# A change to a kernel

A Trainium2 kernel in raw Bass for eight cores. Each change is traced through the code before it is run; then its result is given, and at the end why.

## The inputs

From the reference program:

~~~python
kernel_name = 'mk_rec_standalone_d1_rec_r8_6b3016'
~~~

The reference program's inputs, by name, type and shape, before any split over the cores:

~~~text
r_x: float32 [512, 40, 64]
L0_rec_Wq0: float32 [128, 64]
L0_rec_Wk0: float32 [128, 64]
L0_rec_Wv0: float32 [128, 64]
L0_rec_Wr0: float32 [128, 64]
L0_rec_lnw0: float32 [128]
L0_rec_lnb0: float32 [128]
L0_rec_Wq1: float32 [128, 128]
L0_rec_Wk1: float32 [128, 128]
L0_rec_Wv1: float32 [128, 128]
L0_rec_Wr1: float32 [128, 128]
L0_rec_lnw1: float32 [128]
L0_rec_lnb1: float32 [128]
L0_rec_Wq2: float32 [128, 128]
L0_rec_Wk2: float32 [128, 128]
L0_rec_Wv2: float32 [128, 128]
L0_rec_Wr2: float32 [128, 128]
L0_rec_lnw2: float32 [128]
L0_rec_lnb2: float32 [128]
L0_rec_Wf: float32 [1, 5120]
L0_rec_bf: float32 [1]
~~~

## The kernel

This version passes the check below. Parts that the changes do not touch are left out, as marked.

~~~python
import concourse.bass as bass
from concourse import mybir
from contextlib import ExitStack
CORES = 8
B, F, E0, D, H, HD, LAYERS = 512, 40, 64, 128, 2, 64, 3
SAMPLES = B // CORES
Q, K, V, R = range(4)
SPT = 3
P = SPT * F
ROWS = -(-SAMPLES // SPT)
TILES = 4
STREAM_TILES = [3, 4, 4, 4, 4, 3]
STREAMS = len(STREAM_TILES)
STREAM_START = [sum(STREAM_TILES[:s]) for s in range(STREAMS)]
assert sum(STREAM_TILES) == ROWS and max(STREAM_TILES) == TILES
SPG = SPT * TILES
TOK = TILES * P
TH = TILES * H
UNITS = STREAMS * LAYERS
LAYER_WEIGHTS = {0: 1, 2: 2}
SCORES_WEIGHTS = {1: 1, 3: 2}
READ_OUT_SLOT = 3
WIDE = 128
PAD = P - F
X_BUFS, PAD_BUFS, NORM_BUFS = 4, 2, 4
EPS = 1e-5
W_SCALE = 64.0
P_SCALE = 64.0
S_SCALE = 1.0 / HD ** 0.5 / W_SCALE
def build(nc, x, w0_qk, w0_vr, w12, ln, read_out, out):
    f32 = mybir.dt.float32
    f16 = mybir.dt.float16
    ALU = mybir.AluOpType
    ACT = mybir.ActivationFunctionType
    AX = mybir.AxisListType
    ctx = ExitStack()
    with ctx:
        def sb(name, shape, dt=f32):
            return ctx.enter_context(nc.sbuf_tensor(name, shape, dt))
        def pb(name, banks=1):
            return ctx.enter_context(nc.psum_tensor(name, [128, banks * 512], f32))
        def sem(name):
            return ctx.enter_context(nc.semaphore(name))
# ... lines 44 to 52 left out
        w12_in = sb("w12_in", [D, LAYERS - 1, 4, D])
        ln_in = sb("ln_in", [D, 2, LAYERS - 1])
        affine = sb("affine", [D, LAYERS - 1, D])
        w_qk = sb("w_qk", [D, 2, D])
        a_hi = sb("a_hi", [D, LAYERS, H, D], f16)
        a_lo = sb("a_lo", [D, LAYERS, H, D], f16)
        vr_hi = sb("vr_hi", [D, LAYERS, 2 * D], f16)
        vr_lo = sb("vr_lo", [D, LAYERS, 2 * D], f16)
        read_out_in = sb("read_out_in", [P, 3 * D + 1])
        wf_scaled = sb("wf_scaled", [P, D])
# ... lines 63 to 66 left out
        neg_bf = sb("neg_bf", [P, 1])
        x_t = sb("x_t", [2 * E0, ROWS * P])
        x0 = sb("x0", [2 * E0, STREAMS, TOK + WIDE - P], f16)
        x_hi = sb("x_hi", [D, X_BUFS, TOK + WIDE - P], f16)
        x_lo = sb("x_lo", [D, X_BUFS, TOK + WIDE - P], f16)
# ... lines 72 to 91 left out
        rstd = sb("rstd", [P, NORM_BUFS, TILES])
        normed = sb("normed", [P, STREAMS, TILES, D])
        weighed = sb("weighed", [P, 2, TILES, D])
        dot_terms = sb("dot_terms", [P, 2, TILES, D])
# ... lines 96 to 99 left out
        d_y = sb("d_y", [ROWS, SPT])
        y_out = sb("y_out", [ROWS, SPT])
        y_ps = pb("y_ps", H)
        vr_ps = pb("vr_ps", 2)
        pt_ps = pb("pt_ps", 2)
        s_ps, xt_ps = pb("s_ps"), pb("xt_ps")
        w_ps = xt_ps
        def a_view(l):
            if l == 0:
                return vr_ps[:].rearrange("p (h c) -> p h c", h=H)[:, :, 0:D]
            return w_ps[:, 0:H * D].rearrange("p (h d) -> p h d", h=H)
        w0_loaded = [sem("w0_qk_loaded"), sem("w0_vr_loaded")]
        x_loaded = [sem(f"x{s}_loaded") for s in range(3)]
        w12_loaded = sem("w12_loaded")
        ln_loaded = sem("ln_loaded")
        read_out_loaded = sem("read_out_loaded")
        warm_set = sem("warm_set")
        zeros_set = sem("zeros_set")
        masks_set = sem("masks_set")
        masks_built = sem("masks_built")
        x0_padded = sem("x0_padded")
        x_hi_padded = sem("x_hi_padded")
        x_lo_padded = sem("x_lo_padded")
        q_hi_zeroed = sem("q_hi_zeroed")
        q_lo_zeroed = sem("q_lo_zeroed")
        q_done = sem("q_done")
        pt_padded = sem("pt_padded")
        affine_built = sem("affine_built")
        qk_copied = sem("qk_copied")
        layer_weights_ready = sem("layer_weights_ready")
# ... lines 130 to 136 left out
        xt_ready = sem("xt_ready")
        x_hi_copied = sem("x_hi_copied")
        x0_lo_copied = sem("x0_lo_copied")
        x_lo_copied = sem("x_lo_copied")
        y_ready = sem("y_ready")
# ... lines 142 to 150 left out
        rsum_own_done = sem("rsum_own_done")
        probs_done = [sem("probs_a_done"), sem("probs_b_done")]
        pt_ready = [sem("pta_ready"), sem("ptb_ready")]
        pt_hi_copied = [sem("pta_hi_copied"), sem("ptb_hi_copied")]
# ... lines 155 to 177 left out
        def layer(k):
            return k // STREAMS
        def stream(k):
            return k % STREAMS
        def exists(k):
            return 0 <= k < UNITS
        def last_layer(k):
            return layer(k) == LAYERS - 1
        def tiles(k):
            return STREAM_TILES[stream(k)]
        def over_slots(slot):
            for k in range(-1, UNITS + 2):
                slot(k)
        def pe_subtracts(k):
            return 0 < k < STREAMS
        def at_once(k):
            return layer(k) > 0 and k < UNITS - 1
        def first_inputs(k):
            return [n for n in (2 * k + 2, 2 * k + 3) if 0 <= n < STREAMS]
        def to_normalise(k):
            return [n for n in (k - 3, k - 2) if exists(n) and (n < UNITS - 2) == (n == k - 3)]
        def dve_dots(k):
            return tiles(k) if k == UNITS - 1 else 2
        def to_sum(k):
            return [n for n in (k - 4,) if k < UNITS and exists(n) and last_layer(n)]
        def to_centre(k):
            return [n for n in (k - 4,) if k < UNITS and exists(n) and last_layer(n)]
        def x_lo_wait(engine, k):
            if layer(k) == 0:
                engine.wait_ge(x0_lo_copied, k + 1)
            else:
                engine.wait_ge(x_lo_copied, k - STREAMS + 1)
        def x_of(buf, k):
            return buf[:, k % (STREAMS if layer(k) == 0 else X_BUFS), :]
        def x_columns(buf, k):
            return x_of(buf, k)[:, 0:tiles(k) * P]
        def x_tile(buf, k, t):
            return x_of(buf, k)[:, t * P:t * P + WIDE]
        def q_columns(buf, k):
            n = tiles(k) * SPT
            return buf[:, k % PAD_BUFS, PAD:PAD + n * P].rearrange("p (n w) -> p n w", w=P)[:, :, 0:F]
        def q_window(buf, k, n):
            at = PAD + n * P - n % SPT * F
            return buf[:, k % PAD_BUFS, at:at + WIDE]
        def by_sample(ap, n):
            return ap.rearrange("p (n f) -> p n f", n=n)
        def pt_view(k):
            nt = tiles(k)
            return pt_ps[0:P, :].rearrange("p (h c) -> p h c", h=2)[:, :, 0:nt * P].rearrange("p h (a f) -> p h a f", f=P)
        def vr_banks(k):
            return y_ps if k == UNITS - 1 else vr_ps
        def vr_view(n, k):
            nt = tiles(k)
            return vr_banks(k)[0:P, :].rearrange("p (t n d) -> p t n d", n=2, d=D)[:, 0:nt, n, :]
        x_loads = ((0, 1), (1, 2), (2, STREAMS))
        @block.sync
        def _(sp):
            def load_x(i):
                first, end = x_loads[i]
                stop = STREAM_START[end] if end < STREAMS else ROWS
                cols = slice(STREAM_START[first] * P, stop * P)
                sp.dma_start(x_t[:, cols], x[:, cols]).then_inc(x_loaded[i], 16)
            sp.dma_start(w0_qk_in[:].rearrange("p n e -> p (n e)"), w0_qk).then_inc(w0_loaded[0], 16)
            load_x(1)
            sp.dma_start(w0_vr_in[:], w0_vr).then_inc(w0_loaded[1], 16)
            sp.dma_start(ln_in[:].rearrange("p a b -> p (a b)"), ln).then_inc(ln_loaded, 16)
            load_x(2)
            sp.dma_start(w12_in[:].rearrange("p l n d -> p (l n d)"), w12).then_inc(w12_loaded, 16)
            sp.dma_start(read_out_in[:], read_out).then_inc(read_out_loaded, 16)
            sp.wait_ge(out_ready, 1)
            sp.dma_start(out, y_out[:]).then_inc(out_written, 16)
            sp.wait_ge(out_written, 16)
        @block.gpsimd
        def _(pool):
            pool.memset(ident[:], 0.0).then_inc(masks_set, 1)
            pool.memset(in_sample[:], P_SCALE).then_inc(masks_set, 1)
            pool.memset(minus_half[:], -0.5).then_inc(masks_built, 1)
            pool.wait_ge(masks_set, 2)
            pool.affine_select(out=ident[:], in_=ident[:], compare_op=ALU.not_equal, fill=1.0, base=0,
                               pattern=[[-1, 128]], channel_multiplier=1).then_inc(masks_built, 1)
            pool.affine_select(out=in_sample[:], in_=in_sample[:], compare_op=ALU.is_ge, fill=0.0, base=0,
                               pattern=[[-F, SPT]], channel_multiplier=1).then_inc(masks_set, 1)
            pool.wait_ge(masks_set, 3)
            pool.affine_select(out=in_sample[:], in_=in_sample[:], compare_op=ALU.is_ge, fill=0.0, base=F - 1,
                               pattern=[[F, SPT]], channel_multiplier=-1).then_inc(masks_built, 1)
            pool.wait_ge(masks_built, 3)
            pool.affine_select(out=centred[:], in_=ident[:], compare_op=ALU.is_ge, fill=-1.0, base=D - 2,
                               pattern=[[0, 128]], channel_multiplier=-1).then_inc(masks_built, 1)
            pool.tensor_scalar(minus_ident[:], ident[:], -1.0, None, ALU.mult).then_inc(masks_built, 1)
            pool.memset(x_hi[:], 1.0).then_inc(x_hi_padded, 1)
            def copy_x0_lo(k):
                before, count = (None, (affine_built, 2 * (LAYERS - 1)), (x0_lo_copied, 2), (x0_lo_copied, 3),
                                 (probs_done[1], 1), (x0_lo_copied, 5))[k]
                pool.wait_ge(before, count)
                pool.wait_ge(x_hi_copied, k + 1)
                at = STREAM_START[k] * P
                own = x_columns(x0, k)[E0:]
                pool.tensor_tensor(own, x_t[E0:, at:at + tiles(k) * P], own, ALU.subtract).then_inc(x0_lo_copied, 1)
                pool.wait_ge(x0_lo_copied, k + 1)
            def affine_matrices():
                pool.wait_ge(ln_loaded, 16)
                pool.wait_ge(masks_built, 4)
                for l in range(LAYERS - 1):
                    pool.tensor_scalar(affine[:, l, 0:D - 1], centred[:, 0:D - 1], ln_in[:, 0, l:l + 1], None, ALU.mult)\
                        .then_inc(affine_built, 1)
                    pool.tensor_copy(affine[:, l, D - 1:D], ln_in[:, 1, l:l + 1]).then_inc(affine_built, 1)
            def read_out_weights():
                pool.wait_ge(read_out_loaded, 16)
                wf, lnw, lnb = (read_out_in[:, n * D:(n + 1) * D] for n in range(3))
                pool.tensor_tensor(wf_scaled[:], wf, lnw, ALU.mult).then_inc(wf_step, 1)
                pool.tensor_tensor(wf_bias[:], wf, lnb, ALU.mult).then_inc(wf_step, 1)
                pool.wait_ge(wf_step, 2)
                pool.tensor_scalar(neg_wf_bias[:], wf_bias[:], -1.0, None, ALU.mult).then_inc(wf_step, 1)
                pool.tensor_scalar(neg_bf[:], read_out_in[:, 3 * D:], -1.0, None, ALU.mult).then_inc(wf_step, 1)
            def own_inverses(k):
                th = tiles(k) * H
                pool.wait_ge(rsum_done, k + 1)
                pool.tensor_tensor(rsum_own[:, k % 2, 0:th, :],
                                   rsum[:, 0:th].rearrange("p (a b) -> p a b", b=1).to_broadcast([P, th, SPT]),
                                   in_sample[:].rearrange("p (a b) -> p a b", a=1).to_broadcast([P, th, SPT]),
                                   ALU.mult).then_inc(rsum_own_done, 1)
            def normalise(k):
                nt = tiles(k)
                for half in range(2):
                    own = slice(half * nt, (half + 1) * nt)
                    if exists(k - 1):
                        pool.wait_ge(pt_ready[half], k)
                    pool.tensor_tensor(probs[:, half * TILES:half * TILES + nt, :, :],
                                       expd[:, k % 2, own, :].rearrange("p a (s f) -> p a s f", s=1).to_broadcast([P, nt, SPT, F]),
                                       rsum_own[:, k % 2, own, :].rearrange("p a (s f) -> p a s f", f=1).to_broadcast([P, nt, SPT, F]),
                                       ALU.mult).then_inc(probs_done[half], 1)
            def inverse_deviation(k):
                nt = tiles(k)
                if exists(k - NORM_BUFS) and last_layer(k - NORM_BUFS):
                    pool.wait_ge(z_done, stream(k - NORM_BUFS) + 1)
                pool.wait_ge(var_eps_done, k + 1)
                pool.tensor_tensor(rstd[:, k % NORM_BUFS, 0:nt], var_eps[:, k % 2, 0:nt], minus_half[:, 0:nt], ALU.pow).then_inc(rstd_done, 1)
            def apply_norm(k):
                pool.wait_ge(neg_mean_done, k + 1)
                pool.wait_ge(rstd_done, k + 1)
                for t in range(tiles(k)):
                    ins = pool.tensor_scalar(normed[:, stream(k), t, :], o_sb[:, k % 2, t, :], neg_mean[:, k % 2, t:t + 1],
                                             rstd[:, k % NORM_BUFS, t:t + 1], ALU.add, ALU.mult)
                ins.then_inc(normed_done, 1)
            def weigh(k):
                of = slice(dve_dots(k), tiles(k))
                pool.wait_ge(relu_done, 2 * (k + 1))
                if stream(k) >= 2:
                    pool.wait_ge(dots_done, stream(k) - 1)
                pool.tensor_tensor(weighed[:, k % 2, of, :], o_sb[:, k % 2, of, :],
                                   wf_scaled[:].rearrange("p (a d) -> p a d", a=1).to_broadcast([P, tiles(k) - dve_dots(k), D]),
                                   ALU.mult).then_inc(weighed_done, 1)
            def slot(k):
                one = k - 1
                if k == -1:
                    affine_matrices()
                if k < 1:
                    for n in first_inputs(k):
                        if n > 0:
                            copy_x0_lo(n)
                if exists(one):
                    own_inverses(one)
                    pool.wait_ge(rsum_own_done, one + 1)
                    normalise(one)
                if k == 1:
                    for n in first_inputs(k):
                        copy_x0_lo(n)
                if k == READ_OUT_SLOT:
                    read_out_weights()
                for n in to_normalise(k):
                    if last_layer(n) and dve_dots(n) < tiles(n):
                        weigh(n)
                    inverse_deviation(n)
                    if not last_layer(n):
                        apply_norm(n)
            over_slots(slot)
        @block.scalar
        def _(act):
            first = slice(0, STREAM_TILES[0] * P)
            act.dma_start(x_t[0:E0, first], x[0:E0, first]).then_inc(x_loaded[0], 16)
            act.wait_ge(warm_set, 1)
            act.activation(warm[:], warm[:], ACT.Exp).then_inc(warm_set, 1)
            def copy_x_hi(k):
                cols = tiles(k) * P
                if layer(k) == 0:
                    act.wait_ge(x_loaded[[i for i, (a, b) in enumerate(x_loads) if a <= k < b][0]], 16)
                    at = STREAM_START[k] * P
                    parts = slice(0, E0) if k == 0 else slice(0, 2 * E0)
                    act.activation(x_columns(x0, k)[parts], x_t[parts, at:at + cols], ACT.Copy).then_inc(x_hi_copied, 1)
                else:
                    act.wait_ge(x_hi_padded, 1)
                    act.wait_ge(x_lo_padded, 1)
                    act.wait_ge(xt_ready, k - STREAMS + 1)
                    act.activation(x_columns(x_hi, k)[0:D - 1], xt_ps[0:D - 1, 0:cols], ACT.Copy).then_inc(x_hi_copied, 1)
            def spread(k):
                if k == 0:
                    act.wait_ge(q_hi_zeroed, 1)
                if k == STREAMS:
                    act.wait_ge(q_lo_zeroed, PAD_BUFS)
                if exists(k - PAD_BUFS):
                    act.wait_ge(scores_ready, k - PAD_BUFS + 1)
                x_lo_wait(act, k)
                for buf, q in ((x0, q_hi),) if layer(k) == 0 else ((x_hi, q_hi), (x_lo, q_lo)):
                    ins = act.activation(q_columns(q, k), by_sample(x_columns(buf, k), tiles(k) * SPT), ACT.Copy)
                ins.then_inc(q_done, 1)
            def a_high(l):
                act.wait_ge(a_ready, H * (l + 1))
                act.activation(a_hi[:, l, :, :], a_view(l), ACT.Copy, scale=W_SCALE).then_inc(a_hi_done, 1)
            def vr_weights_high(l):
                source = w0_vr_in[:] if l == 0 else w_ps[:, 2 * D:4 * D]
                if l == 0:
                    act.wait_ge(w0_loaded[1], 16)
                else:
                    act.wait_ge(layer_weights_ready, l)
                act.activation(vr_hi[:, l, :], source, ACT.Copy, scale=W_SCALE).then_inc(vr_hi_done, 1)
            def copy_qk(l):
                act.wait_ge(layer_weights_ready, l)
                act.activation(w_qk[:].rearrange("p n d -> p (n d)"), w_ps[:, 0:2 * D], ACT.Copy).then_inc(qk_copied, 1)
            def copy_y_hi(k, h):
                cols = tiles(k) * P
                act.wait_ge(y_ready, H * k + h + 1)
                if exists(k - 1):
                    act.wait_ge(scores_ready, k)
                act.activation(y_hi[:, h, 0:cols], y_ps[:, h * 512:h * 512 + cols], ACT.Copy).then_inc(y_hi_copied, 1)
            def copy_y0_lo(k):
                cols = tiles(k) * P
                act.wait_ge(y_low_ready, sum(pe_subtracts(n) for n in range(k + 1)))
                act.activation(y_lo[:, 0, 0:cols], y_ps[:, 0:cols], ACT.Copy).then_inc(y_lo_copied, 1)
            def exp(k):
                th = tiles(k) * H
                act.wait_ge(shift_done, k + 1)
                if exists(k - 2):
                    for done in probs_done:
                        act.wait_ge(done, k - 1)
                act.activation(expd[:, k % 2, 0:th, :], shifted[:, 0:th, :], ACT.Exp, scale=S_SCALE).then_inc(exp_done, 1)
            def copy_v_hi(k):
                act.wait_ge(vr_ready, k + 1)
                act.activation(v_hi[:, k % 2, 0:tiles(k), :], vr_view(0, k), ACT.Copy, scale=1.0 / P_SCALE)\
                    .then_inc(v_hi_copied, 1)
            def copy_pt_hi(k, half):
                nt = tiles(k)
                act.wait_ge(pt_ready[half], k + 1)
                if k == 0:
                    act.wait_ge(pt_padded, 2)
                act.activation(pt_hi[:, k % 2, half * nt:(half + 1) * nt, 0:P],
                               pt_view(k)[:, half, :, :], ACT.Copy)\
                    .then_inc(pt_hi_copied[half], 1)
            def relu(k, half):
                nt = tiles(k)
                of = slice(0, 2) if half == 0 else slice(2, nt)
                act.wait_ge(o_ready, 2 * k + half + 1)
                if exists(k - 2) and half == 0:
                    if last_layer(k - 2):
                        act.wait_ge(weighed_done, stream(k - 2) + 1)
                        act.wait_ge(dve_dots_done, stream(k - 2) + 1)
                    else:
                        act.wait_ge(normed_done, k - 1)
                act.activation(o_sb[:, k % 2, of, :], vr_view(1, k)[:, of, :], ACT.Relu).then_inc(relu_done, 1)
            def norm_terms(k):
                nt = tiles(k)
                act.wait_ge(mean_var_done, k + 1)
                if exists(k - 2):
                    act.wait_ge(rstd_done, k - 1)
                act.activation(var_eps[:, k % 2, 0:nt], mean_var[:, k % NORM_BUFS, 0:nt, 1], ACT.Copy, bias=EPS * W_SCALE ** 2)\
                    .then_inc(var_eps_done, 1)
                if not last_layer(k):
                    if exists(k - 2):
                        act.wait_ge(normed_done, k - 1)
                    act.activation(neg_mean[:, k % 2, 0:nt], mean_var[:, k % NORM_BUFS, 0:nt, 0], ACT.Copy, scale=-1.0).then_inc(neg_mean_done, 1)
            def sum_weighed(k):
                act.wait_ge(weighed_done, stream(k) + 1)
                for t in range(dve_dots(k), tiles(k)):
                    row = STREAM_START[stream(k)] + t
                    ins = act.activation(weighed[:, k % 2, t, :], weighed[:, k % 2, t, :], ACT.Copy,
                                         accum_out=dots[:, row:row + 1])
                ins.then_inc(dots_done, 1)
            def slot(k):
                now, after, one, two = k, k + 1, k - 1, k - 2
                if k == -1:
                    copy_x_hi(0)
                    a_high(0)
                    spread(0)
                if k in (0, 1):
                    for n in first_inputs(k):
                        copy_x_hi(n)
                if exists(two) and k < UNITS:
                    copy_v_hi(two)
                if k - 1 in SCORES_WEIGHTS:
                    a_high(SCORES_WEIGHTS[k - 1])
                for n in to_sum(k):
                    sum_weighed(n)
                if k == 0:
                    vr_weights_high(0)
                if k - 1 in LAYER_WEIGHTS:
                    copy_qk(LAYER_WEIGHTS[k - 1])
                    vr_weights_high(LAYER_WEIGHTS[k - 1])
                if exists(after) and after > 0:
                    spread(after)
                if exists(after):
                    copy_y_hi(after, 0)
                    copy_y_hi(after, 1)
                if k == -1:
                    copy_x_hi(1)
                if k < UNITS:
                    for n in to_normalise(k):
                        norm_terms(n)
                if exists(now):
                    exp(now)
                if k == UNITS:
                    copy_pt_hi(one, 0)
                    copy_pt_hi(one, 1)
                if exists(two) and k <= UNITS:
                    relu(two, 0)
                    relu(two, 1)
                if exists(after) and pe_subtracts(after):
                    copy_y0_lo(after)
                if exists(k + 2) and layer(k + 2) > 0:
                    copy_x_hi(k + 2)
                if exists(one) and k < UNITS:
                    copy_pt_hi(one, 0)
                    copy_pt_hi(one, 1)
                if k == UNITS - 1:
                    copy_v_hi(one)
                    sum_weighed(k - 3)
                    copy_v_hi(now)
                if k == UNITS:
                    sum_weighed(k - 3)
                    norm_terms(k - 3)
                    relu(one, 0)
                    relu(one, 1)
                    norm_terms(two)
                if k == UNITS + 1:
                    sum_weighed(k - 3)
                    norm_terms(two)
# ... lines 512 to 515 left out
        @block.vector
        def _(dve):
            dve.memset(warm[:], 0.0).then_inc(warm_set, 1)
            dve.memset(zeros[:], 0.0).then_inc(zeros_set, 1)
            for s in range(STREAMS):
                dve.memset(x0[:, s, STREAM_TILES[s] * P:STREAM_TILES[s] * P + WIDE - P], 0.0).then_inc(x0_padded, 1)
            for part in (pt_hi, pt_lo):
                dve.memset(part[:, :, :, P:], 0.0).then_inc(pt_padded, 1)
            dve.memset(q_hi[:], 0.0).then_inc(q_hi_zeroed, 1)
            dve.memset(x_lo[:], 0.0).then_inc(x_lo_padded, 1)
            def zero_q_lo(n):
                dve.memset(q_lo[:, n, :], 0.0).then_inc(q_lo_zeroed, 1)
            def copy_first_x_lo():
                dve.wait_ge(x_hi_copied, 1)
                hi, lo = x_columns(x0, 0)[0:E0], x_columns(x0, 0)[E0:]
                dve.tensor_tensor(lo, x_t[0:E0, 0:tiles(0) * P], hi, ALU.subtract).then_inc(x0_lo_copied, 1)
            def copy_x_lo(k):
                cols = tiles(k) * P
                dve.wait_ge(x_hi_copied, k + 1)
                dve.tensor_tensor(x_columns(x_lo, k)[0:D - 1], xt_ps[0:D - 1, 0:cols],
                                  x_columns(x_hi, k)[0:D - 1], ALU.subtract).then_inc(x_lo_copied, 1)
            def a_low(l):
                dve.wait_ge(a_hi_done, l + 1)
                dve.scalar_tensor_tensor(a_lo[:, l, :, :], a_view(l), W_SCALE, a_hi[:, l, :, :], ALU.mult, ALU.subtract)\
                    .then_inc(a_lo_done, 1)
            def vr_weights_low(l):
                source = w0_vr_in[:] if l == 0 else w_ps[:, 2 * D:4 * D]
                dve.wait_ge(vr_hi_done, l + 1)
                dve.scalar_tensor_tensor(vr_lo[:, l, :], source, W_SCALE, vr_hi[:, l, :], ALU.mult, ALU.subtract)\
                    .then_inc(vr_lo_done, 1)
            def copy_y_lo(k, first, end):
                cols = tiles(k) * P
                dve.wait_ge(y_hi_copied, H * k + end)
                dve.tensor_tensor(y_lo[:, first:end, 0:cols],
                                  y_ps[:].rearrange("p (h c) -> p h c", h=H)[:, first:end, 0:cols],
                                  y_hi[:, first:end, 0:cols], ALU.subtract).then_inc(y_lo_copied, end - first)
            def maxima(k):
                th = tiles(k) * H
                scores = s_ps[0:P, 0:th * F].rearrange("p (a f) -> p a f", f=F)
                dve.wait_ge(scores_ready, k + 1)
                dve.tensor_reduce(smax[:, 0:th], scores, AX.X, ALU.max).then_inc(max_done, 1)
            def shift(k):
                th = tiles(k) * H
                scores = s_ps[0:P, 0:th * F].rearrange("p (a f) -> p a f", f=F)
                dve.wait_ge(max_done, k + 1)
                dve.tensor_tensor(shifted[:, 0:th, :], scores,
                                  smax[:, 0:th].rearrange("p (a b) -> p a b", b=1).to_broadcast([P, th, F]),
                                  ALU.subtract).then_inc(shift_done, 1)
            def sum_exps(k):
                th = tiles(k) * H
                dve.wait_ge(exp_done, k + 1)
                dve.tensor_reduce(ssum[:, 0:th], expd[:, k % 2, 0:th, :], AX.X, ALU.add).then_inc(sum_done, 1)
            def invert_sums(k):
                th = tiles(k) * H
                dve.wait_ge(sum_done, k + 1)
                if exists(k - 1):
                    dve.wait_ge(rsum_own_done, k)
                dve.reciprocal(rsum[:, 0:th], ssum[:, 0:th]).then_inc(rsum_done, 1)
            def copy_v_lo(k):
                nt = tiles(k)
                dve.wait_ge(v_hi_copied, k + 1)
                dve.scalar_tensor_tensor(v_lo[:, k % 2, 0:nt, :], vr_view(0, k), 1.0 / P_SCALE, v_hi[:, k % 2, 0:nt, :],
                                         ALU.mult, ALU.subtract).then_inc(v_lo_copied, 1)
            def copy_pt_lo(k, first, end):
                nt = tiles(k)
                lo, hi = (part[:, k % 2, 0:2 * nt, 0:P].rearrange("p (h a) f -> p h a f", h=2)[:, first:end, :, :]
                          for part in (pt_lo, pt_hi))
                for half in range(first, end):
                    dve.wait_ge(pt_hi_copied[half], k + 1)
                dve.tensor_tensor(lo, pt_view(k)[:, first:end, :, :], hi, ALU.subtract).then_inc(pt_lo_copied, end - first)
            def statistics(k):
                nt = tiles(k)
                for t in range(nt):
                    dve.wait_ge(relu_done, 2 * k + t // 2 + 1)
                    ins = dve.bn_stats(stats[:, k % 2, t, :], o_sb[:, k % 2, t, :])
                ins.then_inc(stats_done, 1)
            def sum_dots(k):
                dve.wait_ge(wf_step, 4)
                for t in range(dve_dots(k)):
                    row = STREAM_START[stream(k)] + t
                    ins = dve.scalar_tensor_tensor(dot_terms[:, k % 2, t, :], o_sb[:, k % 2, t, :], 1.0, wf_scaled[:],
                                                   ALU.mult, ALU.mult, accum_out=dots[:, row:row + 1])
                ins.then_inc(dve_dots_done, 1)
            def moments(k):
                nt = tiles(k)
                dve.wait_ge(stats_done, k + 1)
                if exists(k - NORM_BUFS) and not last_layer(k - NORM_BUFS):
                    dve.wait_ge(normed_done, k - NORM_BUFS + 1)
                for t in range(nt):
                    ins = dve.bn_aggr(mean_var[:, k % NORM_BUFS, t, :], stats[:, k % 2, t, :])
                ins.then_inc(mean_var_done, 1)
            def read_out_sums():
                dve.wait_ge(wf_step, 4)
                dve.tensor_reduce(wf_sum[:], wf_scaled[:], AX.X, ALU.add).then_inc(wf_ready, 1)
                dve.tensor_reduce(neg_wfb_sum[:], neg_wf_bias[:], AX.X, ALU.add).then_inc(wf_ready, 1)
            def rows_of(k):
                first = STREAM_START[stream(k)]
                return slice(first, first + tiles(k))
            def centre_dots(k):
                nt, s, rows = tiles(k), stream(k), rows_of(k)
                dve.wait_ge(mean_var_done, k + 1)
                dve.wait_ge(dve_dots_done, s + 1)
                if dve_dots(k) < nt:
                    dve.wait_ge(dots_done, s + 1)
                dve.wait_ge(wf_ready, 2)
                dve.scalar_tensor_tensor(centred_dots[:, rows], mean_var[:, k % NORM_BUFS, 0:nt, 0], wf_sum[:], dots[:, rows],
                                         ALU.mult, ALU.subtract).then_inc(centred_done, 1)
            def scale_dots(k):
                nt, s, rows = tiles(k), stream(k), rows_of(k)
                dve.wait_ge(centred_done, s + 1)
                dve.wait_ge(rstd_done, k + 1)
                dve.tensor_tensor(neg_z[:, rows], centred_dots[:, rows], rstd[:, k % NORM_BUFS, 0:nt], ALU.mult).then_inc(z_done, 1)
            def slot(k):
                now, after, one, two = k, k + 1, k - 1, k - 2
                if k == -1:
                    copy_first_x_lo()
                    a_low(0)
                if exists(two) and k < UNITS:
                    copy_v_lo(two)
                if k - 1 in LAYER_WEIGHTS:
                    vr_weights_low(LAYER_WEIGHTS[k - 1])
                if k - 1 in SCORES_WEIGHTS:
                    a_low(SCORES_WEIGHTS[k - 1])
                if exists(now):
                    maxima(now)
                for n in to_centre(k):
                    centre_dots(n)
                if exists(k - 3) and k < UNITS:
                    moments(k - 3)
                if exists(now):
                    shift(now)
                for n in to_centre(k):
                    scale_dots(n)
                if k == 0:
                    vr_weights_low(0)
                    zero_q_lo(1)
                if exists(after):
                    for h in range(1 if pe_subtracts(after) else 0, H):
                        copy_y_lo(after, h, h + 1)
                if k == -1:
                    zero_q_lo(0)
                if k == READ_OUT_SLOT + 1:
                    read_out_sums()
                if exists(now):
                    sum_exps(now)
                if now == UNITS - 1:
                    invert_sums(now)
                if k == UNITS:
                    copy_pt_lo(one, 0, 1)
                    copy_pt_lo(one, 1, 2)
                    moments(k - 3)
                    sum_dots(k - 3)
                if exists(two):
                    statistics(two)
                if k == UNITS:
                    moments(two)
# ... lines 672 to 677 left out
                if exists(one) and k < UNITS:
                    if at_once(one):
                        copy_pt_lo(one, 0, 2)
                    else:
                        copy_pt_lo(one, 0, 1)
                        copy_pt_lo(one, 1, 2)
# ... lines 684 to 699 left out
            dve.wait_ge(y_exp, 1)
            dve.tensor_scalar(d_y[:], e_y[:], 1.0, None, ALU.add).then_inc(head_step, 1)
            dve.wait_ge(head_step, 1)
            dve.reciprocal(y_out[:], d_y[:]).then_inc(out_ready, 1)
        @block.tensor
        def _(pe):
            def warm_up(products):
                pe.wait_ge(zeros_set, 1)
                for _ in range(products):
                    pe.matmul(pt_ps[:, 0:512], zeros[:, 0:128], zeros[:], start=True, stop=True)
            def first_scores_weights():
                pe.wait_ge(w0_loaded[0], 16)
                for h in range(H):
                    rows = slice(h * HD, (h + 1) * HD)
                    pe.matmul(a_view(0)[:, h, :], w0_qk_in[rows, 1, :], w0_qk_in[rows, 0, :], start=True, stop=True)\
                        .then_inc(a_ready, 1)
            def affine_weights(l):
                pe.wait_ge(w12_loaded, 16)
                pe.wait_ge(affine_built, 2 * l)
                pe.wait_ge(a_lo_done, l)
                w = w12_in[:, l - 1, :, :]
                for n in (Q, K):
                    pe.matmul(w_ps[:, n * D:(n + 1) * D], w[:, n, :], affine[:, l - 1, :], start=True, stop=True)
                pe.matmul(w_ps[:, 2 * D:4 * D], affine[:, l - 1, :], w[:, V:R + 1, :].rearrange("p n d -> p (n d)"),
                          start=True, stop=True).then_inc(layer_weights_ready, 1)
            def scores_weights(l):
                pe.wait_ge(qk_copied, l)
                pe.wait_ge(vr_lo_done, l + 1)
                for h in range(H):
                    rows = slice(h * HD, (h + 1) * HD)
                    if h > 0:
                        pe.wait_ge(a_ready, H * l + h)
                    pe.matmul(a_view(l)[:, h, :], w_qk[rows, K, :], w_qk[rows, Q, :], start=True, stop=True)\
                        .then_inc(a_ready, 1)
            def transpose_input(k):
                pe.wait_ge(normed_done, k - STREAMS + 1)
                if k == STREAMS:
                    pe.wait_ge(a_lo_done, LAYERS)
                for t in range(tiles(k)):
                    ins = pe.transpose(xt_ps[:, t * P:(t + 1) * P], normed[:, stream(k), t, :], ident[0:P, 0:P])
                ins.then_inc(xt_ready, 1)
            def project_keys(k):
                cols = tiles(k) * P
                l = layer(k)
                if k == 0:
                    pe.wait_ge(a_hi_done, 1)
                elif k % STREAMS == 0:
                    pe.wait_ge(a_lo_done, l + 1)
                pe.wait_ge(x_hi_copied, k + 1)
                x_lo_wait(pe, k)
                if k == 0:
                    for h in range(H):
                        pe.matmul(y_ps[:, h * 512:h * 512 + cols], a_hi[:, l, h, :], x_columns(x0, k), start=True, stop=False)
                    pe.wait_ge(a_lo_done, 1)
                    for h in range(H):
                        pe.matmul(y_ps[:, h * 512:h * 512 + cols], a_lo[:, l, h, :], x_columns(x0, k),
                                  start=False, stop=True).then_inc(y_ready, 1)
                    return
                for h in range(H):
                    if l == 0:
                        parts = ((a_hi[:, l, h, :], x_columns(x0, k)), (a_lo[:, l, h, :], x_columns(x0, k)))
                    else:
                        hi, lo = a_hi[:, l, h, :], a_lo[:, l, h, :]
                        parts = ((hi, x_columns(x_hi, k)), (lo, x_columns(x_hi, k)), (hi, x_columns(x_lo, k)))
                    for m, (a, xs) in enumerate(parts):
                        ins = pe.matmul(y_ps[:, h * 512:h * 512 + cols], a, xs, start=(m == 0), stop=(m == len(parts) - 1))
                    ins.then_inc(y_ready, 1)
            def subtract_y_high(k, h):
                cols = tiles(k) * P
                if k == 1:
                    pe.wait_ge(masks_built, 5)
                pe.wait_ge(y_hi_copied, H * k + h + 1)
                pe.matmul(y_ps[:, h * 512:h * 512 + cols], minus_ident[:], y_hi[:, h, 0:cols], start=False, stop=True,
                          skip_group_check=True).then_inc(y_low_ready, 1)
            def project_values(k):
                l = layer(k)
                if k % STREAMS == 0:
                    pe.wait_ge(vr_lo_done, l + 1)
                if k == 0:
                    pe.wait_ge(x0_padded, STREAMS)
                for t in range(tiles(k)):
                    if k == UNITS - 1 and t == 0:
# ... lines 782 to 784 left out
                    if l == 0:
                        xs = x_tile(x0, k, t)
                        parts = ((xs, vr_hi[:, l, :]), (xs, vr_lo[:, l, :]))
                    else:
                        hi, lo = x_tile(x_hi, k, t), x_tile(x_lo, k, t)
                        parts = ((hi, vr_hi[:, l, :]), (hi, vr_lo[:, l, :]), (lo, vr_hi[:, l, :]))
                    for m, (xs, w) in enumerate(parts):
                        ins = pe.matmul(vr_banks(k)[:, t * 2 * D:(t + 1) * 2 * D], xs, w, start=(t % 2 == 0 and m == 0),
                                        stop=(m == len(parts) - 1), skip_group_check=True)
                ins.then_inc(vr_ready, 1)
            def scores(k):
# ... lines 796 to 800 left out
                for t in range(tiles(k)):
                    for s in range(SPT):
                        n = t * SPT + s
                        hi, lo = (y[:, :, n * F:(n + 1) * F] for y in (y_hi, y_lo))
                        if layer(k) == 0:
                            xs = q_window(q_hi, k, n)
                            parts = ((xs, hi), (xs, lo))
                        else:
                            x_h, x_l = q_window(q_hi, k, n), q_window(q_lo, k, n)
                            parts = ((x_h, hi), (x_h, lo), (x_l, hi))
                        for m, (xs, y) in enumerate(parts):
                            ins = pe.matmul(s_ps[:, t * H * F:(t + 1) * H * F], xs, y,
                                            start=(s == 0 and m == 0), stop=(s == SPT - 1 and m == len(parts) - 1))
                ins.then_inc(scores_ready, 1)
            def transpose_probs(k):
                nt = tiles(k)
                if k == 0:
                    pe.wait_ge(masks_built, 4)
                for half in range(2):
                    pe.wait_ge(probs_done[half], k + 1)
                    if exists(k - 1):
                        pe.wait_ge(pt_lo_copied, 2 * k)
                    for a in range(nt):
                        ins = pe.transpose(pt_view(k)[:, half, a, :],
                                           probs[:, half * TILES + a, :, :].rearrange("p s f -> p (s f)"), ident[0:P, 0:P])
                    ins.then_inc(pt_ready[half], 1)
            def attend(k):
# ... lines 828 to 830 left out
                for a in range(2 * nt):
                    if a % nt == 0:
                        pe.wait_ge(pt_hi_copied[a // nt], k + 1)
                        pe.wait_ge(pt_lo_copied, 2 * k + (2 if at_once(k) else a // nt + 1))
                    t, h = a // H, a % H
                    d = slice(h * HD, (h + 1) * HD)
# ... lines 837 to 841 left out
            def slot(k):
                now, after, one, two = k, k + 1, k - 1, k - 2
                if k == -1:
                    warm_up(3)
                    first_scores_weights()
                    warm_up(2)
                if exists(now):
                    scores(now)
                if exists(after):
                    project_keys(after)
                if k == -1:
                    warm_up(3)
                if exists(two) and k != UNITS:
                    attend(two)
                if exists(after) and pe_subtracts(after):
                    subtract_y_high(after, 0)
                if k + 2 >= STREAMS and exists(k + 2):
                    transpose_input(k + 2)
                if exists(one):
                    transpose_probs(one)
                if k == UNITS:
                    attend(two)
                if exists(one) and one != UNITS - 1:
                    project_values(one)
                if k == UNITS - 1:
                    project_values(now)
                if k in LAYER_WEIGHTS:
                    affine_weights(LAYER_WEIGHTS[k])
                if k in SCORES_WEIGHTS:
                    scores_weights(SCORES_WEIGHTS[k])
# ... lines 872 to 874 left out
            pe.matmul(to, neg_wfb_sum[:].to_broadcast([P, ROWS]), in_sample[:], start=True, stop=False)
            pe.wait_ge(z_done, STREAMS)
            pe.matmul(to, neg_z[:], in_sample[:], start=False, stop=True).then_inc(logits_ready, 1)
_PRE = "L0_rec_"
def kernel(**inputs):
# ... lines 880 to 883 left out
    def of(name, l):
        return _np.asarray(inputs[f"{_PRE}{name}{l}"])
# ... lines 886 to 902 left out
    args = [nc.dram_tensor(n, a.shape, _mybir.dt.from_np(a.dtype), kind="ExternalInput").ap() for n, a in per_core[0].items()]
    out = nc.dram_tensor("out_y", (ROWS, SPT), _mybir.dt.float32, kind="ExternalOutput").ap()
# ... lines 905 to 911 left out
~~~

## The check

Each version is built for the chip and then run in the instruction-level simulator with its race detector on. The run must end, and the outputs must be finite and agree with the reference within bounds. A version can fail by a data race, a semaphore race, a deadlock, NaN or inf, wrong values, a read of memory that it has not written, or a refusal by the build. The simulator fills memory that was never written with NaN and refuses most reads of bytes that still belong to an earlier tile.

## Change 1, to the kernel above

~~~diff
--- before.py
+++ after.py
@@ -109,8 +109,8 @@
                 return vr_ps[:].rearrange("p (h c) -> p h c", h=H)[:, :, 0:D]
             return w_ps[:, 0:H * D].rearrange("p (h d) -> p h d", h=H)
         w0_loaded = [sem("w0_qk_loaded"), sem("w0_vr_loaded")]
-        x_loaded = [sem(f"x{s}_loaded") for s in range(3)]
-        w12_loaded = sem("w12_loaded")
+        x_loaded = [sem(f"x{s}_loaded") for s in range(5)]
+        w12_loaded = [sem(f"w{l}_loaded") for l in range(1, LAYERS)]
         ln_loaded = sem("ln_loaded")
         read_out_loaded = sem("read_out_loaded")
         warm_set = sem("warm_set")
@@ -189,7 +189,9 @@
             for k in range(-1, UNITS + 2):
                 slot(k)
         def pe_subtracts(k):
-            return 0 < k < STREAMS
+            return 1 < k < STREAMS
+        def loaded_once(k):
+            return k < 3
         def at_once(k):
             return layer(k) > 0 and k < UNITS - 1
         def first_inputs(k):
@@ -229,20 +231,28 @@
         def vr_view(n, k):
             nt = tiles(k)
             return vr_banks(k)[0:P, :].rearrange("p (t n d) -> p t n d", n=2, d=D)[:, 0:nt, n, :]
-        x_loads = ((0, 1), (1, 2), (2, STREAMS))
+        x_loads = ((0, 1), (1, 2), (2, 3), (3, 4), (4, STREAMS))
+        def x_part(k):
+            return slice(0, E0) if loaded_once(k) else slice(0, 2 * E0)
         @block.sync
         def _(sp):
             def load_x(i):
                 first, end = x_loads[i]
                 stop = STREAM_START[end] if end < STREAMS else ROWS
                 cols = slice(STREAM_START[first] * P, stop * P)
-                sp.dma_start(x_t[:, cols], x[:, cols]).then_inc(x_loaded[i], 16)
+                sp.dma_start(x_t[x_part(first), cols], x[x_part(first), cols]).then_inc(x_loaded[i], 16)
+            def load_w12(l):
+                sp.dma_start(w12_in[:, l - 1, :, :].rearrange("p n d -> p (n d)"),
+                             w12[:, (l - 1) * 4 * D:l * 4 * D]).then_inc(w12_loaded[l - 1], 16)
             sp.dma_start(w0_qk_in[:].rearrange("p n e -> p (n e)"), w0_qk).then_inc(w0_loaded[0], 16)
             load_x(1)
+            sp.dma_start(ln_in[:].rearrange("p a b -> p (a b)"), ln).then_inc(ln_loaded, 16)
             sp.dma_start(w0_vr_in[:], w0_vr).then_inc(w0_loaded[1], 16)
-            sp.dma_start(ln_in[:].rearrange("p a b -> p (a b)"), ln).then_inc(ln_loaded, 16)
             load_x(2)
-            sp.dma_start(w12_in[:].rearrange("p l n d -> p (l n d)"), w12).then_inc(w12_loaded, 16)
+            load_x(3)
+            load_w12(1)
+            load_x(4)
+            load_w12(2)
             sp.dma_start(read_out_in[:], read_out).then_inc(read_out_loaded, 16)
             sp.wait_ge(out_ready, 1)
             sp.dma_start(out, y_out[:]).then_inc(out_written, 16)
@@ -266,9 +276,11 @@
             pool.tensor_scalar(minus_ident[:], ident[:], -1.0, None, ALU.mult).then_inc(masks_built, 1)
             pool.memset(x_hi[:], 1.0).then_inc(x_hi_padded, 1)
             def copy_x0_lo(k):
-                before, count = (None, (affine_built, 2 * (LAYERS - 1)), (x0_lo_copied, 2), (x0_lo_copied, 3),
-                                 (probs_done[1], 1), (x0_lo_copied, 5))[k]
-                pool.wait_ge(before, count)
+                if k == 3:
+                    pool.wait_ge(affine_built, 2 * (LAYERS - 1))
+                if k == 4:
+                    pool.wait_ge(probs_done[1], 1)
+                pool.wait_ge(x0_lo_copied, k)
                 pool.wait_ge(x_hi_copied, k + 1)
                 at = STREAM_START[k] * P
                 own = x_columns(x0, k)[E0:]
@@ -333,7 +345,7 @@
                     affine_matrices()
                 if k < 1:
                     for n in first_inputs(k):
-                        if n > 0:
+                        if not loaded_once(n):
                             copy_x0_lo(n)
                 if exists(one):
                     own_inverses(one)
@@ -362,7 +374,7 @@
                 if layer(k) == 0:
                     act.wait_ge(x_loaded[[i for i, (a, b) in enumerate(x_loads) if a <= k < b][0]], 16)
                     at = STREAM_START[k] * P
-                    parts = slice(0, E0) if k == 0 else slice(0, 2 * E0)
+                    parts = x_part(k)
                     act.activation(x_columns(x0, k)[parts], x_t[parts, at:at + cols], ACT.Copy).then_inc(x_hi_copied, 1)
                 else:
                     act.wait_ge(x_hi_padded, 1)
@@ -457,9 +469,6 @@
                     copy_x_hi(0)
                     a_high(0)
                     spread(0)
-                if k in (0, 1):
-                    for n in first_inputs(k):
-                        copy_x_hi(n)
                 if exists(two) and k < UNITS:
                     copy_v_hi(two)
                 if k - 1 in SCORES_WEIGHTS:
@@ -478,11 +487,18 @@
                     copy_y_hi(after, 1)
                 if k == -1:
                     copy_x_hi(1)
+                if k == 0:
+                    copy_x_hi(2)
                 if k < UNITS:
                     for n in to_normalise(k):
                         norm_terms(n)
                 if exists(now):
                     exp(now)
+                if k == 0:
+                    copy_x_hi(3)
+                if k == 1:
+                    copy_x_hi(4)
+                    copy_x_hi(5)
                 if k == UNITS:
                     copy_pt_hi(one, 0)
                     copy_pt_hi(one, 1)
@@ -525,10 +541,11 @@
             dve.memset(x_lo[:], 0.0).then_inc(x_lo_padded, 1)
             def zero_q_lo(n):
                 dve.memset(q_lo[:, n, :], 0.0).then_inc(q_lo_zeroed, 1)
-            def copy_first_x_lo():
-                dve.wait_ge(x_hi_copied, 1)
-                hi, lo = x_columns(x0, 0)[0:E0], x_columns(x0, 0)[E0:]
-                dve.tensor_tensor(lo, x_t[0:E0, 0:tiles(0) * P], hi, ALU.subtract).then_inc(x0_lo_copied, 1)
+            def copy_x0_lo(k):
+                at = STREAM_START[k] * P
+                dve.wait_ge(x_hi_copied, k + 1)
+                hi, lo = x_columns(x0, k)[0:E0], x_columns(x0, k)[E0:]
+                dve.tensor_tensor(lo, x_t[0:E0, at:at + tiles(k) * P], hi, ALU.subtract).then_inc(x0_lo_copied, 1)
             def copy_x_lo(k):
                 cols = tiles(k) * P
                 dve.wait_ge(x_hi_copied, k + 1)
@@ -628,7 +645,7 @@
             def slot(k):
                 now, after, one, two = k, k + 1, k - 1, k - 2
                 if k == -1:
-                    copy_first_x_lo()
+                    copy_x0_lo(0)
                     a_low(0)
                 if exists(two) and k < UNITS:
                     copy_v_lo(two)
@@ -648,14 +665,15 @@
                     scale_dots(n)
                 if k == 0:
                     vr_weights_low(0)
-                    zero_q_lo(1)
                 if exists(after):
                     for h in range(1 if pe_subtracts(after) else 0, H):
                         copy_y_lo(after, h, h + 1)
-                if k == -1:
-                    zero_q_lo(0)
+                if k in (-1, 0):
+                    copy_x0_lo(k + 2)
                 if k == READ_OUT_SLOT + 1:
                     read_out_sums()
+                if k in (1, 2):
+                    zero_q_lo(k - 1)
                 if exists(now):
                     sum_exps(now)
                 if now == UNITS - 1:
@@ -714,7 +732,7 @@
                     pe.matmul(a_view(0)[:, h, :], w0_qk_in[rows, 1, :], w0_qk_in[rows, 0, :], start=True, stop=True)\
                         .then_inc(a_ready, 1)
             def affine_weights(l):
-                pe.wait_ge(w12_loaded, 16)
+                pe.wait_ge(w12_loaded[l - 1], 16)
                 pe.wait_ge(affine_built, 2 * l)
                 pe.wait_ge(a_lo_done, l)
                 w = w12_in[:, l - 1, :, :]
@@ -766,7 +784,7 @@
                     ins.then_inc(y_ready, 1)
             def subtract_y_high(k, h):
                 cols = tiles(k) * P
-                if k == 1:
+                if k == 2:
                     pe.wait_ge(masks_built, 5)
                 pe.wait_ge(y_hi_copied, H * k + h + 1)
                 pe.matmul(y_ps[:, h * 512:h * 512 + cols], minus_ident[:], y_hi[:, h, 0:cols], start=False, stop=True,
~~~

### Trace

1. Hunks, in order.
- Semaphores: `x_loaded` grows from 3 to 5, and `w12_loaded` becomes a list of 2.
- `pe_subtracts` becomes `1 < k < STREAMS`, and `loaded_once(k)` is k < 3.
- `x_loads` gets five ranges. `x_part` picks 64 or 128 partitions of `x_t` and `x`. The w12 load is split in two, and the SP order changes.
- Pool `copy_x0_lo` gets new waits and serves streams 3, 4, 5 only.
- ACT `copy_x_hi` uses `x_part` and moves later in slots 0 and 1.
- DVE `copy_x0_lo(k)` now serves streams 0, 1, 2. `zero_q_lo` moves to slots 1 and 2.
- PE: `affine_weights` waits on `w12_loaded[l - 1]`, and the `masks_built` wait moves to k == 2.

2. Loads. `load_x(1)` takes stream 1, `x_t[0:64]`, columns 360 to 840. `load_x(2)` takes stream 2, 64 partitions. `load_x(3)` takes stream 3 and `load_x(4)` streams 4 and 5, all 128 partitions. ACT's own DMA feeds stream 0 and `x_loaded[0]`. The ACT lookup `a <= k < b` gives index 3 for k = 3 and index 4 for k = 4, 5. Each semaphore has one DMA of 16, which the Trainium skill's DMA page names as the full count meaning all data landed.

3. Do the unwritten rows 64 to 127 of `x_t` for streams 1 and 2 get read? ACT reads `x_t[parts, ...]` with `parts = x_part(k)`, so 0:64. DVE reads `x_t[0:E0, ...]`. Pool reads `x_t[E0:, ...]`, but slot -1 skips n = 0, 1 by `if not loaded_once(n)`, and slot 0 skips n = 2. Pool's first copy is n = 3, whose rows are loaded. No unwritten read.

4. Values. DVE writes x0 rows 64 to 127 as `x_t[0:E0] - hi`. Pool's form subtracts the hi copy from the second half of x. The old stream 0 used the first half in the same role, so the layout [hi; lo] stays. How x is filled is in left-out lines of `kernel`; the 64-row split was already consumed for stream 0 with the same `a_hi` and `vr_hi`. Both DVE inputs start at partition 0, so the start-quadrant hazard of the VectorE page does not arise.

5. Counts on `x0_lo_copied`. Increments 1, 2, 3 come from DVE's in-order queue. Pool does `pool.wait_ge(x0_lo_copied, k)` before k = 3, 4, 5, then waits k + 1 after each. So value k + 1 always means streams 0 to k. Could Pool's stream 3 increment come early and satisfy `x0_lo_copied >= 3` in place of DVE's stream 2? The wait for 3 precedes it, so no.

6. Readers of x0. `spread(1)` on ACT waits 2, and `project_keys(2)` on PE waits `x_hi_copied >= 3` and `x0_lo_copied >= 3`. `spread` names no `x_hi_copied` wait, but the DVE copy waited `x_hi_copied >= k + 1` before incrementing, so hi is covered. `project_values` follows `project_keys` of the same stream on PE. The columns past each stream's last tile come from the pad memsets, with `x0_padded` still awaited.

7. Deadlock, slot -1. ACT: hi(0), `a_high(0)`, `spread(0)`, `copy_y_hi(0, 0)` and `(0, 1)`, hi(1). DVE: lo(0), `a_low(0)`, y lo for both heads, then lo(1), which needs hi(1). ACT reaches hi(1) without lo(1). PE's `project_keys(0)` needs lo(0) and a weights only. No cycle.

8. Slot 0. ACT: `vr_weights_high(0)`, `spread(1)` needing lo(1) (done in DVE slot -1), `copy_y_hi(1, h)` needing `y_ready` 3 and 4 and scores(0), hi(2), exp(0), hi(3). DVE: `maxima(0)`, `shift(0)`, `vr_weights_low(0)`, `copy_y_lo(1, 0, 1)` at `y_hi_copied >= 3`, `(1, 1, 2)` at 4, lo(2) at `x_hi_copied >= 3`, `sum_exps(0)`. Exp(0) needs `shift_done` 1, which precedes lo(2) on DVE. Pool's lo(3) needs lo(2) and hi(4th count); neither needs Pool beyond `affine_built`. It runs on.

9. Slot 1. ACT first needs `layer_weights_ready` 1, from PE slot 0, which needs `w12_loaded[0]`, `affine_built >= 2` and `a_lo_done >= 1`; all come earlier. Then `spread(2)` at `x0_lo_copied >= 3`, `copy_y_hi(2, h)`, exp(1), hi(4), hi(5), `copy_y0_lo(2)`, `copy_pt_hi(0)`. Pool normalises unit 0 first, then lo(4) and lo(5) wait hi counts 5 and 6. ACT reaches those without unit 0's probabilities: exp(1) has no k - 2 wait. PE's `transpose_probs(0)` precedes only `copy_pt_hi(0)`, after hi(5). Slot 2's `spread(3)` finds count 4 from Pool. No cycle in the printed order.

10. Dropping unit 1's subtraction. DVE now makes both y lo heads for k = 1, and ACT skips `copy_y0_lo(1)`. For k = 2 the ACT wait is `sum(pe_subtracts(n) for n in range(3))` = 1, and PE's first `y_low_ready` increment is unit 2's. `y_lo_copied` still gains two per unit. The exact wait in `scores` is left out; the count it sees is unchanged.

11. PSUM banks. `copy_y_lo(1, 0, 1)` reads y_ps bank 0 at `y_hi_copied >= 3`, when ACT has finished bank 0 and may read bank 1. Head 1 waits 4. PE increments `y_ready` per head on the last matmul, and writes bank 1 while ACT reads bank 0. No two engines share a bank here. The y_lo overwrite follows scores(0), since `copy_y_hi(1, 0)` waits `scores_ready` 1.

12. `minus_ident` is first used by `subtract_y_high(2, 0)`, and the wait `masks_built >= 5` moved with it to k == 2. Closed.

13. `zero_q_lo(0)` and `(1)` now sit in DVE slots 1 and 2. The first q_lo writer is `spread(6)` in ACT slot 5, behind `q_lo_zeroed >= 2`; its first PE reader is unit 6. Neither memset carries a wait.

14. w12 halves. l = 1 takes columns 0:512 into `w12_in[:, 0]`, l = 2 takes 512:1024 into `w12_in[:, 1]`. `affine_weights(2)` waits `w12_loaded[1]`. Later reads are only in this function among printed lines. Earlier `ln_in` and later `w0_vr_in` keep their own semaphores.

15. Weighing up. Nothing fails in the printed lines. The riskiest new access is DVE's write of x0 rows 64 to 127 for streams 1 and 2, beside Pool's increments on the same semaphore; `pool.wait_ge(x0_lo_copied, k)` and the DVE wait on `x_hi_copied` close it. The left-out lines of `scores` and `slot` leave a small remainder. The forecast is a pass.

Verdict before the run: it passes the check (chance of passing: 90 in 100).

### Result

The version passed the check. It also gave the right result on a Trainium2 chip.

## Why change 1 passed

A near version failed with a data race:

~~~text
RaceCondition: Serialization hazard (Pool instruction with Q7 core 4 reading SBUF partitions 64-79 then Pool instruction with Q7 core 0 reading SBUF partitions 64-79): the earlier instruction is Pool instruction #18 and engine Pool is only synchronized with Pool instructions through #12 when the current instruction issues; two Q7 cores both reading, or both writing, the same 16 SBUF partitions at the same time can corrupt data and hang the Pool engine (seen on trn2 hardware). Make the Pool engine wait for the earlier instruction's completion before it issues the current one.
Earlier instruction:
[cut]
~~~

From that version to this one:

~~~diff
--- before.py
+++ after.py
@@ -277,6 +277,9 @@
             pool.memset(x_hi[:], 1.0).then_inc(x_hi_padded, 1)
             def copy_x0_lo(k):
-                before, count = {3: (x0_lo_copied, 3), 4: (probs_done[1], 1), 5: (x0_lo_copied, 5)}[k]
-                pool.wait_ge(before, count)
+                if k == 3:
+                    pool.wait_ge(affine_built, 2 * (LAYERS - 1))
+                if k == 4:
+                    pool.wait_ge(probs_done[1], 1)
+                pool.wait_ge(x0_lo_copied, k)
                 pool.wait_ge(x_hi_copied, k + 1)
                 at = STREAM_START[k] * P
~~~

The place where the change could most easily break is Pool's first `copy_x0_lo`, for stream 3. Its operands start at partition 64, so by the message's count core 0 reads partitions 64-79. The instructions of `affine_matrices()` read their operands from partition 0, so there core 4 reads 64-79. The message decides the rule: two Q7 cores may not both read, or both write, the same 16 partitions at once. The GPSIMD page adds that consecutive Pool instructions are no barrier between cores.

The line that keeps it right is `pool.wait_ge(affine_built, 2 * (LAYERS - 1))`, a wait for 4, the increment of the last affine instruction. The kernel before had the same wait at stream 1, then Pool's first copy. The near version's table began `3: (x0_lo_copied, 3)`. That count now comes from DVE's copies of streams 0, 1 and 2, so it says nothing about Pool. Its run reports Pool instruction #18 still unsynchronized. Of the lines that differ only that wait has an effect: the new wait for 4 at stream 4 repeats the one that ends stream 3's copy. So the pair is an affine instruction and the stream 3 copy; the message, cut here, does not show which affine instruction.

Stream 4 follows partition-0 work again and is held by `probs_done[1]`; stream 5 by the `x0_lo_copied` count of stream 4. This version passed on a chip; no chip run of the near version is shown.

The trace in hindsight. The forecast was right, but the deciding hazard was never examined: no step compares the Q7 cores of the affine instructions with those of the 64-partition copies, and the finding names DVE's writes as the riskiest access. Step 5's counts are correct, yet settle only who increments.

Step 7 is inexact in "needs lo(0) and a weights only": `project_keys` also waits `x_hi_copied` at 1, though lo(0) already implies that count. Step 9 is false in "precedes only `copy_pt_hi(0)`": on PE `project_values(0)` and `scores_weights(1)` follow `transpose_probs(0)` in slot 1 too.

Step 10 left the `y_lo` wait in `scores` unseen and step 15 the rest of `scores` and `slot`; the pass in simulator and on chip settles these doubts for this version.

To carry over. When work moves off Pool, check whether the first remaining Pool instruction whose operands start at another partition still waits for Pool's own earlier instructions. A count now raised by another engine does not by itself order Pool's Q7 cores.
